# A change to a kernel

A Trainium2 kernel in raw Bass. Each change is traced through the code before it is run; then its result is given, and at the end why.

## The inputs

From the reference program:

~~~python
kernel_name = 'mk_perceiver_d1_seqx_r4_7771d5'
~~~

The reference program's inputs, by name, type and shape:

~~~text
x: float32 [64, 64, 256]
ctx_768: float32 [64, 256, 192]
L0_xattn_Wq: float32 [256, 1024]
L0_xattn_Wk: float32 [192, 1024]
L0_xattn_Wv: float32 [192, 1024]
L0_xattn_Wo: float32 [1024, 256]
L0_xattn_bo: float32 [256]
L0_attn_wq: float32 [1024, 256]
L0_attn_wk: float32 [1024, 256]
L0_attn_wv: float32 [1024, 256]
L0_attn_wo: float32 [256, 1024]
L0_ffn_router_kernel_DE: float32 [256, 8]
L0_ffn_kernel_gating_EDF: float32 [8, 256, 512]
L0_ffn_kernel_up_EDF: float32 [8, 256, 512]
L0_ffn_kernel_down_EFD: float32 [8, 512, 256]
~~~

## The kernel

This version passes the check below. Parts that the changes do not touch are left out, as marked.

~~~python
from contextlib import ExitStack
import concourse.bass as bass
from concourse import mybir
ALU = mybir.AluOpType
ACT = mybir.ActivationFunctionType
AX_X = mybir.AxisListType.X
F32 = mybir.dt.float32
F32R = mybir.dt.float32r
P = 128
HEAD = 64
MIN_TILES = 5
EPS = 1e-5
MASKED = -1e30
DMA = 16
def wait(eng, sem, value):
    if isinstance(value, int) and value <= 0:
        return
    eng.wait_ge(sem, value)
# ... lines 19 to 24 left out
def round_pool(nc, hi, src, zero):
    return nc.gpsimd.tensor_tensor(hi, src, zero[:].to_broadcast(list(src.shape)), ALU.add)
# ... lines 27 to 31 left out
def three_pass(pe, out, pairs, skip=False):
    for i, (lhs, rhs) in enumerate(pairs):
        mm = pe.matmul(out, lhs, rhs, start=(i == 0), stop=(i == len(pairs) - 1))
# ... lines 35 to 37 left out
def layer_kernel(nc, x, ctx_t, wq, wk, wv, wo, bo, sq, sk, sv, so, router, w_gate, w_up, w_down, out):
    NTOK, D = x.shape
    TILES = NTOK // P
    DC = D // P
    _, C, TJ = ctx_t.shape
    J = TJ // 2
# ... lines 44 to 46 left out
    GROUPS = TILES // 2
    STEPS = TILES * PAIRS
    EXPERTS, _, F = w_gate.shape
# ... lines 50 to 53 left out
    with ExitStack() as root:
        def sem(name):
            return root.enter_context(nc.semaphore(name))
        def sbuf(stack, name, shape, dt=F32):
            return stack.enter_context(nc.sbuf_tensor(name, shape, dt))
        def psum(stack, name, shape=(P, HALF)):
            return stack.enter_context(nc.psum_tensor(name, list(shape), F32))
        x_sb = sbuf(root, "x_sb", [P, TILES, D])
# ... lines 62 to 64 left out
        zero = sbuf(root, "zero", [P, 1])
        class Weights:
# ... lines 67 to 70 left out
            def load(self, sp, n):
                for dst, src in self.jobs[n][0]:
                    sp.dma_start(dst, src).then_inc(self.loaded[n], DMA)
            def split_hi(self, act, n):
                dmas, stage, hi, lo = self.jobs[n]
                act.wait_ge(self.loaded[n], DMA * len(dmas))
# ... lines 77 to 83 left out
        def plain_jobs(w, hi, lo, stages):
            w = w.rearrange("(c p) n -> p c n", p=P)
            half = w.shape[1] // 2
            return [([(st.rearrange("p (c n) -> p c n", c=half), w[:, i * half:(i + 1) * half, :])], st,
# ... lines 88 to 90 left out
        def ln_buffers(stack, phase):
            return dict(
# ... lines 93 to 96 left out
                xn=sbuf(stack, f"ln_xn_{phase}", [P, 2, D]),
# ... lines 98 to 101 left out
        def ln_stats(dve, ln, g):
# ... lines 103 to 111 left out
            nc.vector.tensor_scalar(ln["veps"][:], ln["mv"][:, :, 1], EPS, None, ALU.add).then_inc(ln["s_veps"], 1)
# ... lines 113 to 121 left out
        MAX_TILES = 2 * TILES + 1 + (EXPERTS - 2) * MIN_TILES
        SLOT_TILES = MAX_TILES + 1
        FILLS = 8
        assert SLOT_TILES % FILLS == 0
        slots = nc.dram_tensor("slots", (SLOT_TILES * P, D), F32, kind="Internal").ap()
        xn_dram = nc.dram_tensor("xn", (NTOK, D), F32, kind="Internal").ap()
        blank = sbuf(root, "blank", [P, D])
        s_fill = sem("slots_filled")
# ... lines 130 to 133 left out
        with nc.Block() as block:
            @block.gpsimd
            def _(pool):
                nc.gpsimd.memset(blank[:], 0.0).then_inc(s_const, 1)
# ... lines 138 to 140 left out
                nc.gpsimd.memset(zero[:], 0.0).then_inc(s_const, 1)
                pool.wait_ge(s_const, 5)
                nc.gpsimd.affine_select(out=ident[:], in_=ident[:], compare_op=ALU.not_equal, fill=1.0, base=0,
                                        pattern=[[-1, P]], channel_multiplier=1).then_inc(s_const, 1)
                nc.gpsimd.affine_select(out=mask[:], in_=mask[:], compare_op=ALU.is_ge, fill=MASKED, base=0,
# ... lines 146 to 149 left out
        with ExitStack() as ph:
            bo_b = sbuf(ph, "bo_b", [P, D])
# ... lines 152 to 154 left out
            wo_hi, wo_lo = pair_of(ph, "wo", PAIRS * D)
# ... lines 156 to 192 left out
            s_zero = sem("x_qbd_zeroed")
# ... lines 194 to 198 left out
            xt_mm, xt_hi_done, xt_done = sem("x_xt_mm"), sem("x_xt_hi"), sem("x_xt_split")
# ... lines 200 to 205 left out
            def run_tiles(eng, tile):
                for u in range(2):
                    tile(u, u, first=(u == 0), last=False, look=True)
                with eng.Fori(1, GROUPS - 1) as g:
# ... lines 210 to 216 left out
            def _(sp):
                def load(t, u):
                    wait(sp, s_ctx, 3 * (t - 1))
                    wait(sp, s_rem, t - 1)
                    sp.dma_start(ctx_raw[:, u, 0, :], ctx_t[t, 0:P, :]).then_inc(s_raw[u], DMA)
                    sp.dma_start(ctx_raw[0:REM, u, 1, :], ctx_t[t, P:C, :]).then_inc(s_raw[u], DMA)
                    sp.dma_start(ctx_raw[REM:P, u, 1, :], ctx_t[t, P:C, :]).then_inc(s_raw[u], DMA)
                sp.dma_start(x_sb[:, 0:X_FIRST, :], x_dram[:, 0:X_FIRST, :]).then_inc(s_x[0], DMA)
                for n in range(Q_SPLIT):
                    weights.load(sp, n)
                load(0, 0)
                for n in range(Q_SPLIT, O_SPLIT):
                    weights.load(sp, n)
                weights.wait_split(sp, O_SPLIT)
# ... lines 231 to 240 stand in the diff
            def _(pool):
                nc.gpsimd.memset(f32(qbd_hi[:]), 0.0).then_inc(s_zero, 1)
                nc.gpsimd.memset(f32(qbd_lo[:]), 0.0).then_inc(s_zero, 1)
                def split_part(t, u, part):
                    raw = ctx_raw[:, u]
                    if part == 0:
                        pool.wait_ge(s_raw[u], 3 * DMA * (t // 2 + 1))
                        wait(pool, v_mm, PAIRS * (t - 1))
                        round_pool(nc, cx_hi[:, u, :], raw[:, 0, :], zero).then_inc(s_ctx, 1)
                    if part == 1:
                        round_pool(nc, cx_rem[:, u, :], raw[:, 1, :], zero).then_inc(s_ctx, 1)
# ... lines 252 to 255 left out
                def tile(t, u, first, last, look, drain=False):
                    for p in range(PAIRS):
# ... lines 258 to 260 left out
                        if (not first if p < LAG_S else not drain):
                            pool.wait_ge(rinv_done, n)
                            prob = p_sb[:, (p - 1) % 4, :].rearrange("p (b j) -> p b j", b=2)
                            inv = rinv[:, (p - 1) % 4, :].unsqueeze(2).to_broadcast([P, 2, J])
# ... lines 265 to 267 left out
                        if p == 6 and not first:
                            pool.wait_ge(y_added, t)
                            if isinstance(t, int) and t == 1:
                                pool.wait_ge(s_bo, DMA)
                            nc.gpsimd.tensor_tensor(x_sb[:, t - 1, :], x_sb[:, t - 1, :], bo_b[:],
                                                    ALU.add).then_inc(bo_added, 1)
# ... lines 274 to 278 left out
            def _(pe):
                def project_q(m, pair):
                    wait(pe, q_done, m)
                    c = slice(pair * P, (pair + 1) * P)
# ... lines 283 to 285 left out
                def turn_x(g):
# ... lines 287 to 292 left out
                    mm.then_inc(xt_mm, 1)
                def tile(t, u, first, last, look, drain=False):
                    for p in range(PAIRS):
# ... lines 296 to 307 left out
                        if (not first if p < LAG_S else cur):
                            q, uq = (p - 1) % PAIRS, (u if p else 1 - u)
                            wait(pe, k_lo_done, n)
                            if not drain:
                                wait(pe, q_done, PAIRS * (t // 2) + p if p else 0)
                                if p == 0 and u == 1 and isinstance(t, int) and look:
# ... lines 314 to 325 left out
                        if p == 0 and u == 1 and isinstance(t, int) and look:
# ... lines 327 to 333 left out
                        if cur:
                            jt, half = p % 4, p // 4
                            wait(pe, v_done, n)
                            rows = slice(jt * P, (jt + 1) * P)
                            c0 = slice(half * HALF, (half + 1) * HALF)
                            c1 = slice(E + half * HALF, E + (half + 1) * HALF)
# ... lines 340 to 361 left out
                        if p == 4 and not first:
                            if isinstance(t, int) and t == 1:
# ... lines 364 to 366 left out
                            three_pass(pe, y_ps[:, 0:D], [
                                x for q in range(PAIRS) for x in hi_lo(
                                    ot_hi[:, q, :], ot_lo[:, q, :], wo_hi[:, q * D:(q + 1) * D],
                                    wo_lo[:, q * D:(q + 1) * D])]).then_inc(y_mm, 1)
# ... lines 371 to 376 left out
            def heads(ps, qbd, pair, h):
                r = slice(h * HEAD, (h + 1) * HEAD)
                return (ps[r, 0:2 * P].rearrange("p (b q) -> p b q", b=4), qbd[r, pair, :, h * HEAD:(h + 1) * HEAD])
# ... lines 380 to 386 left out
            def _(act):
                def q_hi(m, pair, used):
                    act.wait_ge(q_mm, m + 1)
                    wait(act, s_mm, used)
                    for h in range(2):
                        src, dst = heads(m_ps, qbd_hi, pair, h)
                        split_hi_act(nc, dst, src, SCALE).then_inc(q_hi_done, 1)
                def xt_hi_copy(g):
                    act.wait_ge(xt_mm, g + 1)
                    wait(act, q_mm, PAIRS * g)
                    split_hi_act(nc, xt_hi[:].rearrange("p d t -> p (d t)"), m_ps[:]).then_inc(xt_hi_done, 1)
                def tile(t, u, first, last, look, drain=False):
                    for p in range(PAIRS):
# ... lines 400 to 405 left out
                        if (not first if p < LAG_S else cur):
# ... lines 407 to 411 left out
                            for b in range(2):
                                ex = nc.scalar.activation(p_sb[:, k, b * J:(b + 1) * J], s_ps[1 - w][:, b * J:(b + 1) * J],
                                                          ACT.Exp, bias=nmax[:, k, b:b + 1], scale=1.0,
                                                          accum_out=rsum[:, k, b:b + 1])
                            ex.then_inc(exp_done, 1)
# ... lines 417 to 424 left out
                        if p == 0 and u == 1 and isinstance(t, int) and look:
# ... lines 426 to 447 left out
                act.wait_ge(s_zero, 2)
                run_tiles(act, tile)
            @block.vector
            def _(dve):
                def q_lo(m, pair):
                    dve.wait_ge(q_hi_done, 2 * m + 2)
                    for h in range(2):
                        src, dst = heads(m_ps, qbd_lo, pair, h)
                        _, hi = heads(m_ps, qbd_hi, pair, h)
# ... lines 457 to 462 left out
                def tile(t, u, first, last, look, drain=False):
                    for p in range(PAIRS):
# ... lines 465 to 481 left out
                        if p == 0 and u == 1 and isinstance(t, int) and look:
# ... lines 483 to 500 left out
                        if p == 5 and not first:
                            dve.wait_ge(y_mm, t)
                            nc.vector.tensor_tensor(x_sb[:, t - 1, :], y_ps[:, 0:D], x_sb[:, t - 1, :],
                                                    ALU.add).then_inc(y_added, 1)
# ... lines 505 to 508 left out
                        if p == 7 and u == 1 and isinstance(t, int) and look:
                            dve.wait_ge(s_x[1], DMA)
                        if p == 0 and u == 0 and look:
                            ln_stats(dve, ln, t // 2 + 1)
                        if p == 2 and u == 0 and look:
                            wait(dve, xt_mm, t // 2 + 1)
# ... lines 515 to 518 left out
                dve.wait_ge(s_x[0], DMA)
# ... lines 520 to 527 left out
                dve.wait_ge(s_zero, 2)
                run_tiles(dve, tile)
        xn_sb = sbuf(root, "f_xn", [P, TILES, D])
        s_xn_stored = sem("f_xn_stored")
        with ExitStack() as ph:
# ... lines 533 to 535 left out
            wo_hi, wo_lo = pair_of(ph, "so", PAIRS * D)
# ... lines 537 to 567 left out
            s_zero = sem("s_kbd_zeroed")
            qk_mm, qk_hi_done, qk_done = sem("s_qk_mm"), sem("s_qk_hi"), sem("s_qk_split")
            v_mm, v_done = sem("s_v_mm"), sem("s_v_copied")
            xt_mm, xt_hi_done, xt_done = sem("s_xt_mm"), sem("s_xt_hi"), sem("s_xt_split")
# ... lines 572 to 577 left out
            def run_groups(eng, group):
                for g in range(2):
                    group(g, g, first=(g == 0), look=True, look2=True)
                with eng.Fori(1, GROUPS // 2 - 1) as i:
                    for x in range(2):
                        group(2 * i + x, x, first=False, look=True, look2=True)
                for x in range(2):
                    group(GROUPS - 2 + x, x, first=False, look=(x == 0))
                group(GROUPS, 0, first=False, look=False, drain=True)
            block = ph.enter_context(nc.Block())
            @block.sync
            def _(sp):
                for n in range(O_SPLIT):
                    weights.load(sp, n)
                dram = xn_dram.rearrange("(t p) d -> p t d", p=P)
                with sp.Fori(0, GROUPS) as g:
                    sp.wait_ge(ln_f["s_xn"], 2 * g + 2)
                    sp.dma_start(dram[:, bass.ds(2 * g, 2), :], xn_sb[:, bass.ds(2 * g, 2), :]).then_inc(s_xn_stored, DMA)
            @block.gpsimd
            def _(pool):
                nc.gpsimd.memset(f32(kbd_hi[:]), 0.0).then_inc(s_zero, 1)
                nc.gpsimd.memset(f32(kbd_lo[:]), 0.0).then_inc(s_zero, 1)
                def group(g, x, first, look, look2=False, drain=False):
                    for p in range(PAIRS):
# ... lines 602 to 604 left out
                        if (not first if p < LAG_NORM else not drain):
                            pool.wait_ge(rinv_done, n - 2)
                            prob = p_sb[:, (p - 3) % 4, :].rearrange("p (k j) -> p k j", k=4)
                            inv = rinv[:, (p - 3) % 4, :].unsqueeze(2).to_broadcast([P, 4, P])
# ... lines 609 to 615 left out
            def _(pe):
                def turn_x(g):
# ... lines 618 to 623 left out
                    mm.then_inc(xt_mm, 1)
                def group(g, x, first, look, look2=False, drain=False):
                    for p in range(PAIRS):
# ... lines 627 to 672 left out
                        if cur and w == 0:
                            half, u = p // 4, p // 2 % 2
# ... lines 675 to 680 left out
                            three_pass(pe, v_ps[:], [
                                o for d in range(DC) for o in hi_lo(
                                    xt_hi[:, x, d, rows], xt_lo[:, x, d, rows],
                                    wv_hi[:, d * E + half * HALF:d * E + (half + 1) * HALF],
                                    wv_lo[:, d * E + half * HALF:d * E + (half + 1) * HALF])]).then_inc(v_mm, 1)
                        if w == 1 and (cur if p > LAG_PV + 1 else not first):
# ... lines 687 to 692 left out
                            for u in range(2):
                                tok = slice(u * P, (u + 1) * P)
                                for q in (2 * r, 2 * r + 1):
                                    c = slice(q * D, (q + 1) * D)
                                    for k, (a, m) in enumerate(hi_lo(ot_hi[:, q, tok], ot_lo[:, q, tok], wo_hi[:, c], wo_lo[:, c])):
                                        mm = pe.matmul(y_ps[:, u * D:(u + 1) * D], a, m, start=(q == 0 and u == 0 and k == 0),
# ... lines 699 to 707 left out
            def _(act):
                def xt_hi_copy(g, x):
                    act.wait_ge(xt_mm, g + 1)
                    wait(act, v_mm, 4 * (g - 1))
                    split_hi_act(nc, xt_hi[:, x].rearrange("p d t -> p (d t)"), v_ps[:]).then_inc(xt_hi_done, 1)
                def group(g, x, first, look, look2=False, drain=False):
                    for p in range(PAIRS):
# ... lines 715 to 723 left out
                        if (not first if p < LAG_EXP else cur):
# ... lines 725 to 729 left out
                            for k in range(4):
                                ex = nc.scalar.activation(p_sb[:, s, k * P:(k + 1) * P], sm_sb[:, w, k * P:(k + 1) * P],
                                                          ACT.Exp, bias=nmax[:, s, k:k + 1], scale=1.0,
                                                          accum_out=rsum[:, s, k:k + 1])
                            ex.then_inc(exp_done, 1)
# ... lines 735 to 755 left out
                act.wait_ge(s_zero, 2)
                run_groups(act, group)
            @block.vector
            def _(dve):
# ... lines 760 to 763 left out
                def group(g, x, first, look, look2=False, drain=False):
                    for p in range(PAIRS):
# ... lines 766 to 777 left out
                        if (not first if p < LAG_S else cur):
                            dve.wait_ge(s_mm, n)
                            wait(dve, exp_done, n - 2)
                            nc.vector.tensor_tensor(sm_sb[:, 1 - w, :], s_ps[1 - w][:],
                                                    mask[:].rearrange("p k j -> p (k j)"), ALU.add).then_inc(sm_done, 1)
# ... lines 783 to 799 left out
                        if p == 6 and not first:
                            dve.wait_ge(y_mm, g)
                            tiles = x_sb[:, bass.ds(2 * g - 2, 2), :].rearrange("p u d -> p (u d)")
                            nc.vector.tensor_tensor(tiles, y_ps[:], tiles, ALU.add).then_inc(y_added, 1)
# ... lines 804 to 806 left out
                        if p == 3 and not (isinstance(g, int) and g < 2):
# ... lines 808 to 810 left out
                        if p == 6 and look2:
                            wait(dve, xt_mm, g + 2)
# ... lines 813 to 820 left out
                ln_apply(dve, ln_f, GROUPS - 1, xn_sb)
        moe(nc, sem, sbuf, psum, x_sb, xn_sb, xn_dram, s_xn_stored, ident, router, w_gate, w_up, w_down, slots,
            s_fill, FILLS, out)
def moe(nc, sem, sbuf, psum, x_sb, xn_sb, xn_dram, s_xn_stored, ident, router, w_gate, w_up, w_down, slots,
        s_fill, fills, out):
    _, TILES, D = x_sb.shape
    DC = D // P
    GROUPS = TILES // 2
    EXPERTS, _, F = w_gate.shape
# ... lines 830 to 832 left out
    SLOT_TILES = slots.shape[0] // P
    MAX_TILES = SLOT_TILES - 1
    COLS = 2 * GU + FC * D
    PIECES = 3
    CUT = COLS // PIECES
    MIDDLE = TILES * P // 2
    F16 = mybir.dt.float16
    assert MIDDLE <= 2048 and P - 1 <= 2048 and SLOT_TILES <= 2048 and COLS == CUT * PIECES and MIN_TILES > PIECES + 1
    with ExitStack() as ph:
        gate = [sbuf(ph, f"gate{k}", [P, TILES]) for k in range(2)]
        slot = [sbuf(ph, f"slot{k}", [P, TILES], mybir.dt.uint32) for k in range(2)]
        first_tile = sbuf(ph, "first_tile", [P, EXPERTS + 1], mybir.dt.int32)
        last_tile = sbuf(ph, "last_tile", [P, EXPERTS], mybir.dt.int32)
        token_of = sbuf(ph, "token_of", [P, SLOT_TILES + 1], mybir.dt.uint32)
        raw = sbuf(ph, "e_raw", [P, COLS])
        w_hi = sbuf(ph, "e_w_hi", [P, 2, COLS], F32R)
        w_lo = sbuf(ph, "e_w_lo", [P, 2, COLS], F32R)
        zero = sbuf(ph, "e_zero", [P, 1])
        s_raw, s_zero, s_whi, s_wlo = sem("e_raw_loaded"), sem("e_zero_set"), sem("e_w_hi_done"), sem("e_w_split")
        def load_expert(sp, e):
            sp.dma_start(raw[:, 0:GU].rearrange("p (c f) -> p c f", c=DC),
                         w_gate[e].rearrange("(c p) f -> p c f", p=P)).then_inc(s_raw, DMA)
            sp.dma_start(raw[:, GU:2 * GU].rearrange("p (c f) -> p c f", c=DC),
                         w_up[e].rearrange("(c p) f -> p c f", p=P)).then_inc(s_raw, DMA)
            sp.dma_start(raw[:, 2 * GU:].rearrange("p (c d) -> p c d", c=FC),
                         w_down[e].rearrange("(c p) d -> p c d", p=P)).then_inc(s_raw, DMA)
        with ExitStack() as rt:
            xt_hi = sbuf(rt, "f_xt_hi", [P, 2, DC, 2 * P], F32R)
            xt_lo = sbuf(rt, "f_xt_lo", [P, 2, DC, 2 * P], F32R)
            r_raw = sbuf(rt, "r_raw", [P, DC, EXPERTS])
            r_hi = sbuf(rt, "r_hi", [P, DC, P], F32R)
            r_lo = sbuf(rt, "r_lo", [P, DC, P], F32R)
            lt_sb = sbuf(rt, "lt_sb", [P, 2, 2 * P])
            logit = sbuf(rt, "logit", [P, TILES, EXPERTS])
            prob = sbuf(rt, "prob", [P, TILES, EXPERTS])
            tmp = sbuf(rt, "r_tmp", [P, TILES, EXPERTS])
            hot = [sbuf(rt, f"hot{i}", [P, TILES, EXPERTS]) for i in range(2)]
            both = sbuf(rt, "hot_both", [P, TILES, EXPERTS])
            place = sbuf(rt, "place", [P, TILES, EXPERTS])
            rank = sbuf(rt, "rank", [P, TILES, EXPERTS])
            col = [sbuf(rt, f"r_col{i}", [P, TILES]) for i in range(5)]
            before = sbuf(rt, "before", [P, P])
            ones = sbuf(rt, "ones", [P, P])
            seen = sbuf(rt, "seen", [P, EXPERTS, TILES])
            cnt = sbuf(rt, "cnt", [P, EXPERTS])
            cnt_int = sbuf(rt, "cnt_int", [P, EXPERTS], mybir.dt.int32)
            tiles_int = sbuf(rt, "tiles_int", [P, EXPERTS], mybir.dt.int32)
            tiles = sbuf(rt, "tiles_of", [P, EXPERTS])
            upto = sbuf(rt, "tiles_upto", [P, EXPERTS + 1])
            HOTS = 8
            column = sbuf(rt, "column", [P, P], F16)
            number = sbuf(rt, "number", [P, TILES])
            of_slot = sbuf(rt, "of_slot", [P, 2, TILES])
            slot_int = sbuf(rt, "slot_int", [P, 2, TILES], mybir.dt.int32)
            slot_tile_int = sbuf(rt, "slot_tile_int", [P, 2, TILES], mybir.dt.int32)
            slot_tile = sbuf(rt, "slot_tile", [P, 2, TILES])
            slot_row = sbuf(rt, "slot_row", [P, 2, TILES])
            hot_row = sbuf(rt, "hot_row", [P, HOTS, P], F16)
            hot_tile = sbuf(rt, "hot_tile", [P, HOTS, SLOT_TILES], F16)
            token_f = sbuf(rt, "token_f", [P, SLOT_TILES])
            xt_ps = [psum(rt, f"fxt_ps{i}") for i in range(2)]
            lt_ps = [psum(rt, f"flt_ps{i}") for i in range(2)]
            lg_ps = [psum(rt, f"flg_ps{i}") for i in range(2)]
            both_ps = psum(rt, "f_both_ps")
            pre_ps, tot_ps = both_ps[:, 0:TE], both_ps[:, TE:2 * TE]
            token_ps = psum(rt, "f_token_ps")
            s_router, s_rz, s_rh, s_rl, s_const = sem("f_router"), sem("f_rz"), sem("f_rh"), sem("f_rl"), sem("f_const")
            xt_mm, xt_h, xt_l = sem("f_xt_mm"), sem("f_xt_hi_done"), sem("f_xt_split")
            lt_mm, lt_done, lg_mm, lg_done = sem("f_lt_mm"), sem("f_lt_copied"), sem("f_lg_mm"), sem("f_lg_copied")
            chain, s_exp, s_count = sem("f_chain"), sem("f_exp"), sem("f_count_mm")
            hot_done, hot_used = sem("f_onehot_done"), sem("f_onehot_mm")
            LOGIT_MINUS_MAX, SECOND_MINUS_FIRST, ASSIGNED = 2, 16, 18
            block = rt.enter_context(nc.Block())
            @block.sync
            def _(sp):
                sp.dma_start(r_raw[:], router.rearrange("(c p) e -> p c e", p=P)).then_inc(s_router, DMA)
                load_expert(sp, 0)
                sp.wait_ge(s_router, DMA)
            @block.gpsimd
            def _(pool):
                nc.gpsimd.memset(f32(r_hi[:]), 0.0).then_inc(s_rz, 1)
                nc.gpsimd.memset(f32(r_lo[:]), 0.0).then_inc(s_rz, 1)
                nc.gpsimd.memset(zero[:], 0.0).then_inc(s_zero, 1)
# ... lines 916 to 923 left out
                nc.gpsimd.affine_select(out=before[:], in_=ones[:], compare_op=ALU.is_gt, fill=0.0, base=0,
                                        pattern=[[1, P]], channel_multiplier=-1).then_inc(s_const, 1)
                pool.wait_ge(s_raw, 3 * DMA)
                pool.wait_ge(s_zero, 1)
                for c in range(PIECES):
                    cut = slice(c * CUT, (c + 1) * CUT)
                    round_pool(nc, w_hi[:, 0, cut], raw[:, cut], zero).then_inc(s_whi, 1)
                    pool.wait_ge(s_whi, c + 1)
                    nc.gpsimd.tensor_tensor(w_lo[:, 0, cut], raw[:, cut], f32(w_hi[:, 0, cut]), ALU.subtract).then_inc(s_wlo, 1)
                pool.wait_ge(s_xn_stored, GROUPS * DMA)
                pool.wait_ge(s_fill, fills * DMA)
            @block.tensor
            def _(pe):
                def turn_x(g):
                    wait(pe, xt_l, g - 1)
# ... lines 939 to 942 left out
                    mm.then_inc(xt_mm, 1)
                def logits(g):
                    pe.wait_ge(xt_l, g + 1)
# ... lines 946 to 950 left out
                def turn_logits(g):
                    pe.wait_ge(lt_done, g + 1)
                    wait(pe, lg_done, g - 1)
                    for u in range(2):
                        mm = pe.transpose(lg_ps[g % 2][:, u * P:(u + 1) * P], lt_sb[:, g % 2, u * P:(u + 1) * P], ident[:])
                    mm.then_inc(lg_mm, 1)
                pe.wait_ge(s_rl, 1)
# ... lines 958 to 967 stand in the diff
                pe.matmul(pre_ps[:, 0:TE], before[:], flat, start=True, stop=True)
                pe.matmul(tot_ps[:, 0:TE], ones[:], flat, start=True, stop=True).then_inc(s_count, 1)
                for n in range(2 * TILES):
                    pe.wait_ge(hot_done, 2 * n + 2)
                    pe.matmul(token_ps[:, 0:SLOT_TILES], hot_row[:, n % HOTS, :], hot_tile[:, n % HOTS, :],
                              start=(n == 0), stop=(n == 2 * TILES - 1)).then_inc(hot_used, 1)
            @block.scalar
            def _(act):
                act.wait_ge(s_router, DMA)
                act.wait_ge(s_rz, 2)
                nc.scalar.copy(r_hi[:, :, 0:EXPERTS], r_raw[:]).then_inc(s_rh, 1)
                for i in range(GROUPS + 1):
                    if i < GROUPS:
                        act.wait_ge(xt_mm, i + 1)
                        wait(act, lt_mm, i - 1)
                        split_hi_act(nc, xt_hi[:, i % 2].rearrange("p d t -> p (d t)"), xt_ps[i % 2][:]).then_inc(xt_h, 1)
# ... lines 984 to 987 left out
                        nc.scalar.copy(lt_sb[:, g % 2, :], lt_ps[g % 2][:, 0:2 * P]).then_inc(lt_done, 1)
                act.wait_ge(chain, LOGIT_MINUS_MAX)
                nc.scalar.activation(prob[:], tmp[:], ACT.Exp).then_inc(s_exp, 1)
                act.wait_ge(chain, SECOND_MINUS_FIRST)
                nc.scalar.activation(col[4][:], col[3][:], ACT.Exp).then_inc(s_exp, 1)
            @block.vector
            def _(dve):
# ... lines 995 to 1008 stand in the diff
                count = [0]
                def link(ins):
                    count[0] += 1
                    ins.then_inc(chain, 1)
                    dve.wait_ge(chain, count[0])
                def wide(c):
                    return c[:].unsqueeze(2).to_broadcast([P, TILES, EXPERTS])
                dve.wait_ge(lg_done, GROUPS)
                dve.wait_ge(s_const, EXPERTS + 1)
                link(V.tensor_reduce(col[0][:], logit[:], AX_X, ALU.max))
                link(V.tensor_tensor(tmp[:], logit[:], wide(col[0]), ALU.subtract))
                assert count[0] == LOGIT_MINUS_MAX
                dve.wait_ge(s_exp, 1)
                link(V.tensor_reduce(col[0][:], prob[:], AX_X, ALU.add))
                link(V.reciprocal(col[1][:], col[0][:]))
                link(V.tensor_tensor(prob[:], prob[:], wide(col[1]), ALU.mult))
                for k in range(2):
                    link(V.tensor_reduce(col[1 + k][:], prob[:], AX_X, ALU.max))
                    link(V.tensor_tensor(tmp[:], prob[:], wide(col[1 + k]), ALU.is_equal))
                    link(V.tensor_tensor(tmp[:], tmp[:], rank[:], ALU.mult))
                    link(V.tensor_reduce(col[0][:], tmp[:], AX_X, ALU.max))
                    if k == 0:
                        link(V.tensor_tensor(hot[0][:], tmp[:], wide(col[0]), ALU.is_equal))
                        link(V.scalar_tensor_tensor(out=prob[:].rearrange("p t e -> p (t e)"),
                                                    in0=hot[0][:].rearrange("p t e -> p (t e)"), scalar=-2.0,
                                                    in1=prob[:].rearrange("p t e -> p (t e)"), op0=ALU.mult, op1=ALU.add))
                link(V.tensor_tensor(col[3][:], col[2][:], col[1][:], ALU.subtract))
                assert count[0] == SECOND_MINUS_FIRST
                link(V.tensor_tensor(hot[1][:], tmp[:], wide(col[0]), ALU.is_equal))
                link(V.tensor_tensor(both[:], hot[0][:], hot[1][:], ALU.add))
                assert count[0] == ASSIGNED
                dve.wait_ge(s_exp, 2)
                link(V.tensor_scalar(col[0][:], col[4][:], 1.0, None, ALU.add))
                link(V.reciprocal(gate[0][:], col[0][:]))
                link(V.tensor_tensor(gate[1][:], col[4][:], gate[0][:], ALU.mult))
                dve.wait_ge(s_count, 1)
                link(V.tensor_copy(tmp[:].rearrange("p t e -> p (t e)"), tot_ps[:, 0:TE]))
                for e in range(EXPERTS):
                    last = V.tensor_tensor_scan(seen[:, e, :], ones[:, 0:TILES], tmp[:, :, e], 0.0, ALU.mult, ALU.add)
                link(last)
                link(V.tensor_scalar(cnt_int[:], seen[:, :, TILES - 1], float(P - 1), None, ALU.add))
                link(V.tensor_scalar(tiles_int[:], cnt_int[:], P.bit_length() - 1, None, ALU.arith_shift_right))
                link(V.tensor_scalar(tiles[:], tiles_int[:], float(MIN_TILES), None, ALU.max))
                link(V.memset(upto[:, 0:1], 0.0))
                link(V.tensor_tensor_scan(upto[:, 1:EXPERTS + 1], ones[:, 0:EXPERTS], tiles[:], 0.0, ALU.mult, ALU.add))
                link(V.tensor_copy(first_tile[:], upto[:]))
                link(V.tensor_scalar(last_tile[:], upto[:, 1:EXPERTS + 1], -1.0, None, ALU.add))
                link(V.tensor_scalar(cnt[:], upto[:, 0:EXPERTS], float(P), None, ALU.mult))
                link(V.tensor_tensor(place[:].rearrange("p t e -> p (t e)"), pre_ps[:, 0:TE],
                                     tmp[:].rearrange("p t e -> p (t e)"), ALU.subtract))
                link(V.tensor_tensor(place[:], place[:], seen[:].rearrange("p e t -> p t e"), ALU.add))
                link(V.tensor_tensor(place[:], place[:], cnt[:].unsqueeze(1).to_broadcast([P, TILES, EXPERTS]), ALU.add))
                for k in range(2):
                    link(V.tensor_tensor(hot[k][:], hot[k][:], place[:], ALU.mult))
                    link(V.tensor_reduce(of_slot[:, k, :], hot[k][:], AX_X, ALU.add))
                    V.tensor_copy(slot[k][:], of_slot[:, k, :]).then_inc(chain, 1)
                    count[0] += 1
                link(V.tensor_copy(slot_int[:], of_slot[:]))
                link(V.tensor_scalar(slot_tile_int[:], slot_int[:], P.bit_length() - 1, None, ALU.arith_shift_right))
                link(V.tensor_scalar(slot_tile[:], slot_tile_int[:], 0.0, None, ALU.max))
                link(V.scalar_tensor_tensor(out=slot_row[:], in0=slot_tile[:], scalar=-float(P), in1=of_slot[:],
                                            op0=ALU.mult, op1=ALU.add))
                dve.wait_ge(s_const, EXPERTS + 3)
                for n in range(2 * TILES):
                    t, k = n // 2, n % 2
                    wait(dve, hot_used, n - HOTS + 1)
                    V.tensor_scalar(hot_row[:, n % HOTS, :], column[:], slot_row[:, k, t:t + 1], None,
                                    ALU.is_equal).then_inc(hot_done, 1)
                    V.tensor_scalar(hot_tile[:, n % HOTS, :], column[:, 0:SLOT_TILES], slot_tile[:, k, t:t + 1],
                                    number[:, t:t + 1], ALU.is_equal, ALU.mult).then_inc(hot_done, 1)
                dve.wait_ge(hot_used, 2 * TILES)
                link(V.tensor_scalar(token_f[:], token_ps[:, 0:SLOT_TILES], float(MIDDLE), None, ALU.add))
                link(V.tensor_copy(token_of[:, 0:SLOT_TILES], token_f[:]))
                link(V.memset(token_of[:, SLOT_TILES:SLOT_TILES + 1], 0))
# ... lines 1083 to 1088 stand in the diff
            silu_sb = sbuf(ex, "e_silu", [P, F])
            h_sb = sbuf(ex, "e_h", [P, F])
            ht_hi = sbuf(ex, "e_ht_hi", [P, F], F32R)
            ht_lo = sbuf(ex, "e_ht_lo", [P, F], F32R)
            ys_sb = sbuf(ex, "e_ys", [P, D])
            xt_ps = psum(ex, "e_xt_ps")
            g_ps = psum(ex, "e_g_ps")
# ... lines 1096 to 1102 stand in the diff
            y_mm, y_copied, s_stored = sem("e_y_mm"), sem("e_y_copied"), sem("e_ys_stored")
            s_ended = sem("e_transfers_ended")
            def tile_count(eng):
                return eng.value_load(first_tile[0:1, EXPERTS:EXPERTS + 1], min_val=MIN_TILES * EXPERTS, max_val=MAX_TILES)
            def last_of(eng, e):
                return eng.value_load(last_tile[0:1, e:e + 1], min_val=MIN_TILES * (e + 1) - 1,
                                      max_val=MAX_TILES - MIN_TILES * (EXPERTS - 1 - e) - 1)
            def rows(i):
                return bass.ds(i * P, P)
            def run_tiles(eng, tile):
                start = 0
                for e in range(EXPERTS):
                    bound = dict(min_val=MIN_TILES * (e + 1), max_val=MAX_TILES - MIN_TILES * (EXPERTS - 1 - e))
                    end = eng.value_load(first_tile[0:1, e + 1:e + 2], **bound)
# ... lines 1117 to 1120 left out
                    with eng.Fori(start + (PIECES + 1), end) as i:
                        tile(i, i - 1, e, None)
                    start, last = end, last_of(eng, e)
                return last
            block = ex.enter_context(nc.Block())
            @block.sync
            def _(sp):
                for e in range(1, EXPERTS):
                    sp.wait_ge(s_wlo, PIECES * e)
                    load_expert(sp, e)
# ... lines 1131 to 1154 stand in the diff
                    mm.then_inc(xt_mm, 1)
                def turn_h(i):
                    wait(pe, h_done, i + 1)
                    wait(pe, ht_l, i)
                    for f in range(FC):
                        mm = pe.transpose(ht_ps[:, f * P:(f + 1) * P], h_sb[:, f * P:(f + 1) * P], ident[:])
                    mm.then_inc(ht_mm, 1)
                def gate_up(i, w):
                    pe.wait_ge(xt_l, i + 1)
# ... lines 1164 to 1167 left out
                def down(i, w):
                    pe.wait_ge(ht_l, i + 1)
                    wait(pe, y_copied, i)
                    three_pass(pe, y_ps[:, 0:D], [x for f in range(FC) for x in hi_lo(
                        ht_hi[:, f * P:(f + 1) * P], ht_lo[:, f * P:(f + 1) * P],
                        w_hi[:, w, 2 * GU + f * D:2 * GU + (f + 1) * D],
                        w_lo[:, w, 2 * GU + f * D:2 * GU + (f + 1) * D])]).then_inc(y_mm, 1)
# ... lines 1175 to 1182 left out
                for e in range(EXPERTS):
                    bound = dict(min_val=MIN_TILES * (e + 1), max_val=MAX_TILES - MIN_TILES * (EXPERTS - 1 - e))
# ... lines 1185 to 1187 left out
                    end = pe.value_load(first_tile[0:1, e + 1:e + 2], **bound)
                    with pe.Fori(start + 1 if e else 1, end) as i:
# ... lines 1190 to 1194 left out
            def _(act):
                def step(i):
                    act.wait_ge(xt_mm, i + 1)
                    wait(act, u_mm, i)
                    split_hi_act(nc, xt_hi[:], xt_ps[:, 0:D]).then_inc(xt_h, 1)
# ... lines 1200 to 1207 left out
                def y_copy(i):
                    act.wait_ge(y_mm, i + 1)
                    wait(act, s_stored, DMA * i)
                    nc.scalar.copy(ys_sb[:], y_ps[:, 0:D]).then_inc(y_copied, 1)
                    act.wait_ge(y_copied, i + 1)
                    act.dma_start(slots[rows(i), :], ys_sb[:]).then_inc(s_stored, DMA)
                def tile(i, before, e, piece):
# ... lines 1215 to 1217 left out
                    if piece is not None:
                        if piece == 0:
                            act.wait_ge(s_raw, 3 * DMA * (e + 2))
# ... lines 1221 to 1223 left out
                total = tile_count(act)
# ... lines 1225 to 1230 left out
                act.wait_ge(s_stored, DMA * total)
                act.sem_inc(s_ended, 1)
            @block.vector
            def _(dve):
                def xt_lo_copy(i):
                    dve.wait_ge(xt_h, i + 1)
                    split_lo_dve(nc, xt_lo[:], xt_ps[:, 0:D], xt_hi[:]).then_inc(xt_l, 1)
                def product(i):
                    dve.wait_ge(u_mm, i + 1)
                    dve.wait_ge(silu_done, i + 1)
                    wait(dve, ht_mm, i)
                    nc.vector.tensor_tensor(h_sb[:], u_ps[:], silu_sb[:], ALU.mult).then_inc(h_done, 1)
                def ht_lo_copy(i):
# ... lines 1244 to 1250 stand in the diff
                    ht_lo_copy(before)
                    product(i)
                    xt_lo_copy(i + 1)
                    if piece is not None:
                        dve.wait_ge(s_whi, PIECES * (e + 1) + piece + 1)
                        cut = slice(piece * CUT, (piece + 1) * CUT)
                        split_lo_dve(nc, w_lo[:, (e + 1) % 2, cut], raw[:, cut], w_hi[:, (e + 1) % 2, cut]).then_inc(s_wlo, 1)
                set_token(0)
                set_token(1)
                xt_lo_copy(0)
                set_token(2)
                product(0)
                xt_lo_copy(1)
                last = run_tiles(dve, tile)
                ht_lo_copy(last)
        BUFS = 8
        y_sb = sbuf(ph, "c_y", [P, BUFS, 2, D])
        s_y = [sem(f"c_gathered{i}") for i in range(BUFS)]
        s_half, s_sum, s_out = sem("c_first_added"), sem("c_added"), sem("out_stored")
        STORE = 4
        block = ph.enter_context(nc.Block())
        @block.gpsimd
        def _(pool):
            for t in range(TILES):
                wait(pool, s_sum, t - BUFS + 1)
                for k in range(2):
                    pool.indirect_dma_start(
                        out=y_sb[:, t % BUFS, k, :], out_offset=None, in_=slots,
                        in_offset=bass.IndirectOffsetOnAxis(ap=slot[k][:, t:t + 1], axis=0)).then_inc(s_y[t % BUFS], DMA)
        @block.vector
        def _(dve):
            def add(t, k):
                return nc.vector.scalar_tensor_tensor(
                    out=x_sb[:, t, :], in0=y_sb[:, t % BUFS, k, :], scalar=gate[k][:, t:t + 1], in1=x_sb[:, t, :],
                    op0=ALU.mult, op1=ALU.add)
            for t in range(TILES):
                dve.wait_ge(s_y[t % BUFS], 2 * DMA * (t // BUFS + 1))
                add(t, 0).then_inc(s_half, 1)
                dve.wait_ge(s_half, t + 1)
                add(t, 1).then_inc(s_sum, 1)
        @block.sync
        def _(sp):
            dram = out.rearrange("(t p) d -> p t d", p=P)
            for t in range(0, TILES, STORE):
                sp.wait_ge(s_sum, t + STORE)
                sp.dma_start(dram[:, t:t + STORE, :], x_sb[:, t:t + STORE, :]).then_inc(s_out, DMA)
            sp.wait_ge(s_out, TILES // STORE * DMA)
def kernel(**inputs):
# ... lines 1299 to 1303 left out
    B, S, D = x.shape
    _, J, C = a["ctx_768"].shape
    tiles = B * S // P
    arrays = {
        "x": x.reshape(B * S, D),
# ... lines 1309 to 1322 left out
    args.append(nc.dram_tensor("out_x", (B * S, D), F32, kind="ExternalOutput").ap())
    layer_kernel(nc, *args)
    r = run_bass_kernel_spmd(nc, [feed], core_ids=[0])
    return r.results[0]["out_x"].reshape(B, S, D)
~~~

## The check

Each version is built for the chip and then run in the instruction-level simulator with its race detector on. The run must end, and the outputs must be finite and agree with the reference within bounds. A version can fail by a data race, a semaphore race, a deadlock, NaN or inf, wrong values, a read of memory that it has not written, or a refusal by the build. The simulator fills memory that was never written with NaN and refuses most reads of bytes that still belong to an earlier tile. The race detector takes semaphore waits and drains, with what follows from them, as order. Queue order serves between TensorE's matmuls and transposes, except in the row-tile case below; on another engine it does not order a compute instruction's write after an earlier compute instruction's read, whatever the distance. It also counts as data races, when nothing orders them, two engines on one PSUM bank and 32-partition quadrant, reads included; two matmuls from different row tiles of one tiling mode into one bank and quadrant; and two Pool instructions in which different Q7 cores both read or both write the same 16 partitions, the cores being counted from each operand's start partition. A wait on an engine's compute instruction covers its earlier compute instructions. Most reads of SBUF or PSUM bytes last written under another tensor's name are refused, padding included.

## Change 1, to the kernel above

~~~diff
--- before.py
+++ after.py
@@ -231,10 +231,13 @@
                 load(1, 1)
                 sp.dma_start(x_sb[:, X_FIRST:, :], x_dram[:, X_FIRST:, :]).then_inc(s_x[1], DMA)
                 sp.dma_start(bo_b[:], bo.partition_broadcast(P)).then_inc(s_bo, DMA)
-                for n in range(FILLS):
-                    fill = slots.rearrange("(n t p) d -> n p t d", n=FILLS, p=P)[n]
-                    sp.dma_start(fill, blank[:].unsqueeze(1).to_broadcast([P, SLOT_TILES // FILLS, D])).then_inc(s_fill, DMA)
-                with sp.Fori(1, GROUPS) as g:
+                fill = SLOT_TILES // FILLS
+                with sp.Fori(1, FILLS + 1) as g:
+                    for u in range(2):
+                        load(2 * g + u, u)
+                    sp.dma_start(slots.rearrange("(t p) d -> p t d", p=P)[:, bass.ds(fill * g - fill, fill), :],
+                                 blank[:].unsqueeze(1).to_broadcast([P, fill, D])).then_inc(s_fill, DMA)
+                with sp.Fori(FILLS + 1, GROUPS) as g:
                     for u in range(2):
                         load(2 * g + u, u)
             @block.gpsimd
@@ -958,10 +961,10 @@
                 for i in range(GROUPS + 2):
                     if i < GROUPS:
                         turn_x(i)
+                    if i >= 2:
+                        turn_logits(i - 2)
                     if 1 <= i < GROUPS + 1:
                         logits(i - 1)
-                    if i >= 2:
-                        turn_logits(i - 2)
                 pe.wait_ge(s_const, EXPERTS + 4)
                 pe.wait_ge(chain, ASSIGNED)
                 flat = both[:].rearrange("p t e -> p (t e)")
@@ -995,14 +998,14 @@
                 V = nc.vector
                 dve.wait_ge(s_rh, 1)
                 V.tensor_tensor(r_lo[:, :, 0:EXPERTS], r_raw[:], f32(r_hi[:, :, 0:EXPERTS]), ALU.subtract).then_inc(s_rl, 1)
-                for i in range(GROUPS + 2):
+                for i in range(GROUPS + 3):
                     if 1 <= i < GROUPS + 1:
                         g = i - 1
                         dve.wait_ge(xt_h, g + 1)
                         split_lo_dve(nc, xt_lo[:, g % 2].rearrange("p d t -> p (d t)"), xt_ps[g % 2][:],
                                      xt_hi[:, g % 2].rearrange("p d t -> p (d t)")).then_inc(xt_l, 1)
-                    if i >= 2:
-                        g = i - 2
+                    if i >= 3:
+                        g = i - 3
                         dve.wait_ge(lg_mm, g + 1)
                         V.tensor_copy(logit[:, 2 * g:2 * g + 2, :],
                                       lg_ps[g % 2][:, 0:2 * P].rearrange("p (u e) -> p u e", u=2)[:, :, 0:EXPERTS]).then_inc(lg_done, 1)
@@ -1083,6 +1086,7 @@
         with ExitStack() as ex:
             token_now = sbuf(ex, "e_token_now", [P, 1], mybir.dt.uint32)
             dummy = sbuf(ex, "e_dummy", [P, 1])
+            xs_in = sbuf(ex, "e_xs_in", [P, D])
             xs_sb = sbuf(ex, "e_xs", [P, D])
             xt_hi = sbuf(ex, "e_xt_hi", [P, D], F32R)
             xt_lo = sbuf(ex, "e_xt_lo", [P, D], F32R)
@@ -1096,7 +1100,8 @@
             u_ps = psum(ex, "e_u_ps")
             ht_ps = psum(ex, "e_ht_ps")
             y_ps = psum(ex, "e_y_ps")
-            s_now, s_asked = sem("e_token_now_set"), sem("e_dummy_done")
+            s_now, s_asked, s_moved, s_dummy = (sem("e_token_now_set"), sem("e_gather_asked"), sem("e_xs_moved"),
+                                                sem("e_dummy_done"))
             s_xs, xt_mm, xt_h, xt_l = sem("e_xs_loaded"), sem("e_xt_mm"), sem("e_xt_hi_done"), sem("e_xt_split")
             g_mm, u_mm, silu_done, h_done = sem("e_g_mm"), sem("e_u_mm"), sem("e_silu_done"), sem("e_h_done")
             ht_mm, ht_h, ht_l = sem("e_ht_mm"), sem("e_ht_hi_done"), sem("e_ht_split")
@@ -1131,24 +1136,34 @@
                 sp.wait_ge(s_raw, 3 * DMA * EXPERTS)
             @block.gpsimd
             def _(pool):
-                def gather(i):
+                def gather():
+                    pool.indirect_dma_start(
+                        out=xs_in[:], out_offset=None, in_=xn_dram, engine_sem=s_asked,
+                        in_offset=bass.IndirectOffsetOnAxis(ap=token_now[:], axis=0)).then_inc(s_xs, DMA)
+                def move(i):
+                    pool.wait_ge(s_xs, DMA * i + DMA)
                     wait(pool, xt_mm, i)
-                    wait(pool, s_asked, i)
+                    nc.gpsimd.tensor_tensor(xs_sb[:], xs_in[:], zero[:].to_broadcast([P, D]), ALU.add).then_inc(s_moved, 1)
+                def let_gather(i):
+                    pool.wait_ge(s_moved, i)
                     pool.wait_ge(s_now, i + 1)
-                    nc.gpsimd.tensor_tensor(dummy[:], zero[:], zero[:], ALU.add).then_inc(s_asked, 1)
-                    pool.indirect_dma_start(
-                        out=xs_sb[:], out_offset=None, in_=xn_dram,
-                        in_offset=bass.IndirectOffsetOnAxis(ap=token_now[:], axis=0)).then_inc(s_xs, DMA)
+                    wait(pool, s_dummy, i - 1)
+                    nc.gpsimd.tensor_tensor(dummy[:], zero[:], zero[:], ALU.add).then_inc(s_dummy, 1)
                 total = tile_count(pool)
-                gather(0)
-                with pool.Fori(1, total + 1) as i:
-                    gather(i)
-                pool.wait_ge(s_xs, DMA * total + DMA)
-                pool.sem_inc(s_ended, 1)
+                pool.wait_ge(s_now, 1)
+                gather()
+                move(0)
+                let_gather(1)
+                gather()
+                with pool.Fori(2, total + 1) as i:
+                    move(i - 1)
+                    let_gather(i)
+                    gather()
+                move(total)
             @block.tensor
             def _(pe):
                 def turn_x(i):
-                    pe.wait_ge(s_xs, DMA * i + DMA)
+                    pe.wait_ge(s_moved, i + 1)
                     wait(pe, xt_l, i)
                     for d in range(DC):
                         mm = pe.transpose(xt_ps[:, d * P:(d + 1) * P], xs_sb[:, d * P:(d + 1) * P], ident[:])
@@ -1244,7 +1259,7 @@
                     dve.wait_ge(ht_h, i + 1)
                     split_lo_dve(nc, ht_lo[:], ht_ps[:], ht_hi[:]).then_inc(ht_l, 1)
                 def set_token(i):
-                    wait(dve, s_xs, DMA * i)
+                    wait(dve, s_asked, i)
                     nc.vector.tensor_copy(token_now[:], token_of[:, bass.ds(i, 1)]).then_inc(s_now, 1)
                 def tile(i, before, e, piece):
                     set_token(i + 2)
~~~

### Trace

**1. The hunks, in order.**
- Sync, first phase: the eight `s_fill` DMAs move from a Python loop into `Fori(1, FILLS + 1)`, beside `load`. A second `Fori(FILLS + 1, GROUPS)` takes the remaining loads. It touches `slots`, `blank`, `ctx_raw` and `s_raw`.
- Tensor, router: `turn_logits(i - 2)` moves ahead of `logits(i - 1)`. It touches `lt_ps`, `lg_ps`, `lt_sb`, `lg_mm` and `lt_mm`.
- Vector, router: the copy out of `lg_ps` goes from group `i - 2` to `i - 3`, with `GROUPS + 3` trips.
- Experts: new `xs_in`, [P, D] fp32; new semaphores `s_moved` and `s_dummy`; `s_asked` becomes the gather's `engine_sem`.
- Pool, experts: gather into `xs_in`, copy to `xs_sb`; the closing wait and `sem_inc(s_ended, 1)` go.
- Tensor `turn_x` waits on `s_moved`; Vector `set_token` waits on `s_asked`.

**2. Sizes.** `pre_ps` and `tot_ps` split one bank at `TE`, and `MIDDLE <= 2048` gives TILES ≤ 32. TILES = 32 and EXPERTS = 8 fit these lines: TE = 256, GROUPS = 16, MAX_TILES = 64 + 1 + 30 = 95, SLOT_TILES = 96, `fill` = 12. `y_ps[:]` holding two tiles of D columns fits D = 256. The defining line of `TE` is left out, so that value is consistent rather than printed.

**3. Does the fill cover all of `slots`, and are loads kept?** g = 1 gives offset 0, g = 4 gives 36, g = 8 gives 84, ending at 96. That is the same partition into eight chunks as `(n t p)`. Loads run t = 2..17 in the first loop and 18..31 in the second; tiles 0 and 1 precede both. `s_fill` ends at 8·16 = 128, which is what `pool.wait_ge(s_fill, fills * DMA)` asks. `blank` is set in an earlier block and not written again in printed lines. A delayed load only delays later fills, and no printed line of that phase waits on `s_fill`. Coverage and counts match.

**4. Can the new router order stall?** Tensor trip i runs `turn_x(i)` (needs `xt_l` ≥ i−1), `turn_logits(i-2)` (needs `lt_done` ≥ i−1, `lg_done` ≥ i−3), then `logits(i-1)` (needs `xt_l` ≥ i).
- i = 2: `lt_done` ≥ 1 needs ScalarE's copy of group 0, fed by `logits(0)` of trip 1. The `lg_done` wait is negative and skipped.
- i = 8: `lt_done` ≥ 7 comes from `logits(6)` of trip 7. `lg_done` ≥ 5 is Vector's copy of group 4, in Vector trip 7, which needs `lg_mm` ≥ 5 from Tensor trip 6. `logits(7)` needs `xt_l` ≥ 8, given in Vector trip 8, after that trip-7 copy.
- i = 17: only `turn_logits(15)`; `lt_done` ≥ 16 comes from `logits(15)` of trip 16, and `lg_done` ≥ 14 is the copy of group 13 in Vector trip 16.

ScalarE's `wait(act, lt_mm, i - 1)` before `xt_hi` of group i needs `logits(i-2)`, issued in Tensor trip i−1. Every need points to an earlier trip or earlier work. Vector runs i = 0..18, so its last copy is group 15 and `lg_done` reaches 16.

**5. Is any router buffer reused too early?** `lg_ps[g % 2]` is rewritten by `turn_logits(g)` after `lg_done` ≥ g−1, so the copy of g−2 is done. For `lt_ps[g % 2]`, `turn_logits(g-1)` now precedes `logits(g)` and has waited `lt_done` ≥ g, which is more than needed. For `lt_sb`, `turn_logits(g-2)` still precedes `logits(g)`, so `lt_mm` ≥ g+1 covers its read; ScalarE's exact lines there are left out. Eight PSUM tensors remain, two of them `lg_ps`. The PSUM collision rule in the Trainium skill concerns two engines on one bank and quadrant; the waits above separate writer and reader of each.

**6. The Pool pipeline by hand.**
- Start: `s_now` ≥ 1, then gather 0 into `xs_in`. `move(0)` waits `s_xs` ≥ 16, writes `xs_sb`, `s_moved` = 1. `let_gather(1)` waits `s_moved` ≥ 1 and `s_now` ≥ 2; gather 1.
- Loop i = 2: `move(1)` waits `s_xs` ≥ 32 and `xt_mm` ≥ 1, `s_moved` = 2. `let_gather(2)` waits `s_moved` ≥ 2, `s_now` ≥ 3, `s_dummy` ≥ 1; gather 2.
- Middle i = 20: `s_xs` ≥ 320, `xt_mm` ≥ 19, `s_moved` = 20, `s_now` ≥ 21, gather 20.
- End: gather `total`, then `move(total)` waits `s_xs` ≥ 16·total + 16.

`xs_in` is overwritten only after its reader signalled `s_moved`. `xs_sb` is overwritten only after `turn_x(i-1)` raised `xt_mm`. With one gather in flight, the Trainium skill's warning about two DMAs sharing a semaphore does not bite. The `dummy` writes are chained by `s_dummy`. `xs_in` is filled by gather 0 before its first read, under that name. The move is a legal SBUF fp32 add of zero on Pool, from partition 0 on all operands.

**7. Can `set_token` overwrite an index still being read?** `set_token(i)` waits `s_asked` ≥ i. That count comes from `engine_sem=s_asked` on gather i−1, before its data lands. The Trainium skill says SWDGE descriptors are computed by Q7 cores, so the indices would be consumed at generation. It does not define `engine_sem`. Read as the Pool instruction's own completion, one increment per gather, it orders the index read before the write. `s_asked` ends at total + 1, which meets `set_token(total + 1)`; that column is at most 96 and `token_of` has 97. This access stays the least documented.

**8. Is there a cycle among Pool, Vector and Tensor?** Vector's `set_token(i+2)` needs gather i+1, which needs `move(i)`, `xt_mm` ≥ i and `s_now` ≥ i+2. By then `xt_lo_copy(i)` and `set_token(i+1)` have run, so those are met. At the start, `set_token(2)` needs gather 1, which needs only `move(0)` and `set_token(1)`. `turn_x(i)` needs `s_moved` ≥ i+1 from `move(i)`, whose `xt_mm` ≥ i is the previous transpose. No cycle appears.

**9. What left with the removed Pool tail?** The wait `DMA * total + DMA` survives in `move(total)`. The lost `sem_inc(s_ended, 1)` would hang a wait for 2. The printed Sync, Pool and Vector programs, ScalarE's tail and the combine block contain no wait on `s_ended`; some Tensor and ScalarE lines are left out. The name and position suit an instruction that follows a final wait, a role that `move(total)` now takes.

**10. Space.** `xs_in` adds about 1 KiB per partition at D = 256, after the larger `rt` stack has closed. Two semaphores are added; their total cannot be formed.

**11. Weighing.** No fault follows from the printed lines. The riskiest new access is Vector's rewrite of `token_now` while the gather's data is in flight, closed by `wait(dve, s_asked, i)` with `engine_sem=s_asked`. A hidden waiter on `s_ended` is the smaller doubt. The forecast is a pass.

Verdict before the run: it passes the check (chance of passing: 79 in 100).

### Result

The version failed with a data race.

~~~text
RaceCondition: Single-core race (core 0)
WRITE(e_token_now) without proper synchronization with prior op READ(e_token_now) that updates e_xs_loaded to 16, but this WRITE only waited on e_xs_loaded >= 0.
Prior Instruction I-9528 :  PL DMACopy out=[dt.float32@e_xs_in_set:[[256, 128], [1, 256]]] in=[dt.float32@xn_set:[[256, 4096], [1, 256]], dt.uint32@e_token_now_set:[[1, 128], [1, 1]], R[Pool_last_index_9526]] queue=qPoolDynamic mode=Copy oob_is_err=True cce_op=AluOpType.bypass single_packet=False ant_dge_precooked=False  update:S[e_xs_loaded]+=16 update:S[e_gather_asked]++1
Current Instruction I-11703 : DVE TensorCopy wait:S[e_gather_asked]>=1 out=[dt.uint32@e_token_now_set:[[1, 128], [1, 1]]] in=[dt.uint32@token_of_set+1:[[97, 128], [1, 1]]]  update:S[e_token_now_set]++1
  F
~~~

## Trying a fix

The message pairs gather 0, whose DMA reads `token_now`, with Vector's `set_token(1)`, which writes it. The DMA adds 16 to `e_xs_loaded` and 1 to `e_gather_asked`. The write waited for `e_gather_asked` >= 1, but only for 0 on `e_xs_loaded`. The detector ends the index read with `e_xs_loaded`, so `engine_sem=s_asked` orders nothing for it. The order was `set_token(0)`, gather 0, `s_asked` = 1, then the overwrite. The line `wait(dve, s_asked, i)` in `set_token` set it off. A repair can make write i wait for the full count of gathers 0 to i-1, `DMA * i`. All three opening calls and the loops share this helper, so one line mends them all. Extra index tiles would need slot selection inside runtime loops; `xs_in` and the move can stay.

~~~diff
--- before.py
+++ after.py
@@ -1260,5 +1260,5 @@
                     split_lo_dve(nc, ht_lo[:], ht_ps[:], ht_hi[:]).then_inc(ht_l, 1)
                 def set_token(i):
-                    wait(dve, s_asked, i)
+                    wait(dve, s_xs, DMA * i)
                     nc.vector.tensor_copy(token_now[:], token_of[:, bass.ds(i, 1)]).then_inc(s_now, 1)
                 def tile(i, before, e, piece):
~~~

`set_token(1)` now waits for 16 and `set_token(2)` for 32, so each index read has ended. No cycle follows: gather i-1 needs only `set_token(i-1)`, `move(i-2)` and an earlier transpose. Gather i follows write i, so `s_xs` gets no early increment; the last wait, 16 * (total + 1), equals the final count. No space is added. The unwaited `s_asked` and a left-out user of `s_ended` remain small risks, so a pass is likely. Chance of passing: 88 in 100.

The patched version passed the check.

The run confirms that `wait(dve, s_xs, DMA * i)` ends the race and that no left-out user of `s_ended` fails the check; the patched version was not run on a chip. It cures the fault and keeps `xs_in` and the move. It gives up rewriting `token_now` while a gather's data lands. `engine_sem=s_asked` has no printed waiter left and could go. The forecast's "needs only" omits `wait(pool, s_dummy, i - 1)`, which adds no cycle.

## Why change 1 failed

The rule that decides the case comes from the message: for the detector the gather's index read ends with its data completion count, and `engine_sem` does not end it. Before the change Vector waited for that full count ahead of each index write, which protected the tile. Chip harm is unclear. The Trainium skill's DMA page says Q7 cores compute SWDGE descriptors; the run does not show whether the count on `engine_sem` can come before the index read on a chip.

The trace in hindsight. Step 7 reached the exact pair and closed it wrongly: "Read as the Pool instruction's own completion, one increment per gather, it orders the index read before the write." That step rested on a reading of `engine_sem` with no stated rule behind it, so the ordering was assumed. Step 11 then used that assumption as the line that closes the riskiest access.

The printed diff showed what was lost: `wait(dve, s_xs, DMA * i)` became `wait(dve, s_asked, i)`. The Trainium skill's DMA page gives the full completion count as the ordering that an author has for a DMA. Tracing `set_token(1)` against gather 0 would have left only the unproved signal.

The counts in steps 3, 4, 6 and 8 hold on recount. The doubt in step 9 about the removed `sem_inc(s_ended, 1)` did not matter: the patched version passes without it in Pool's program.

To carry over. When a change swaps a wait on a gather's completion semaphore for an earlier signal such as `engine_sem`, treat the gather's index tile as still being read until the completion count arrives, unless a stated rule says the signal covers that read.
